# Reordering the Vector engine's work around the node-counting loop: lane one-hots built one chunk ahead, segment masks moved after the loop

A Trainium2 kernel in raw Bass, reviewed for correctness before it was run.

## The reference

~~~python
import numpy as np
import jax
import jax.numpy as jnp
def _softmax(x, axis=-1):
    return jax.nn.softmax(x, axis=axis)
def _gelu(x):
    return jax.nn.gelu(x, approximate=True)
def _silu(x):
    return jax.nn.silu(x)
def _sigmoid(x):
    return jax.nn.sigmoid(x)
def _layernorm(x, axis=-1, eps=1e-05):
    m = jnp.mean(x, axis=axis, keepdims=True)
    v = jnp.var(x, axis=axis, keepdims=True)
    return (x - m) / jnp.sqrt(v + eps)
def _scatter_add(tgt, idx, src, axis=0):
    return tgt.at[idx].add(src)
def _segment_sum(src, seg, n):
    return jax.ops.segment_sum(src, seg, n)
kernel_name = 'mk_gnn_resnorm_d2_gnn_r8_a79f28'
def setup_inputs(seed: int=0):
    np.random.seed(seed)
    _w = jnp.asarray
    def _rec_inputs():
        import jax
        import jax.numpy as jnp
        _gk = jax.random.key(seed)
        x = -0.000202 + 1 * jax.random.normal(jax.random.fold_in(_gk, 1), (12500, 64), jnp.float32)
        src = jax.random.randint(jax.random.fold_in(_gk, 2), (200000,), 0, 12500, jnp.int32)
        dst = jnp.minimum((12500 * jax.random.uniform(jax.random.fold_in(_gk, 3), (200000,)) ** 2.0).astype(jnp.int32), 99999)
        _o = jnp.argsort(dst, stable=True)
        src = src[_o]
        dst = dst[_o]
        edge_attr_16 = 0.000196303 + 1.00016 * jax.random.normal(jax.random.fold_in(_gk, 12), (200000, 16), jnp.float32)
        edge_attr_32 = -9.77346e-05 + 0.999888 * jax.random.normal(jax.random.fold_in(_gk, 13), (200000, 32), jnp.float32)
        return (x, src, dst, edge_attr_16, edge_attr_32)
    x, src, dst, edge_attr_16, edge_attr_32 = _rec_inputs()
    def _L0_gnn_setup():
        import jax, jax.numpy as jnp
        import numpy as np
        N, E = (12500, 200000)
        IN_DIM, OUT_DIM, EDGE_DIM, H = (64, 64, 16, 4)
        HD = OUT_DIM // H
        NEG_SLOPE = 0.2
        EPS_SOFTMAX = 1e-08
        EPS_LN = 1e-05
        key = jax.random.key(seed)
        ks = jax.random.split(key, 8)
        return {'x': jax.random.normal(ks[0], (N, IN_DIM), jnp.float32), 'edge_index': jax.random.randint(ks[1], (2, E), 0, N, jnp.int64 if jax.config.jax_enable_x64 else jnp.int32), 'edge_attr': jax.random.normal(ks[2], (E, EDGE_DIM), jnp.float32), 'W_node': jax.random.normal(ks[3], (IN_DIM, OUT_DIM), jnp.float32) / np.sqrt(IN_DIM), 'W_edge': jax.random.normal(ks[4], (EDGE_DIM, H), jnp.float32) / np.sqrt(EDGE_DIM), 'attn_src': jax.random.normal(ks[5], (H, HD), jnp.float32), 'attn_dst': jax.random.normal(ks[6], (H, HD), jnp.float32), 'ln_gamma': jnp.ones((OUT_DIM,), jnp.float32), 'ln_beta': jnp.zeros((OUT_DIM,), jnp.float32)}
    _L0_gnn_all = _L0_gnn_setup()
    _L0_gnn_in = {k: v for k, v in _L0_gnn_all.items() if k in ('W_node', 'W_edge', 'attn_src', 'attn_dst', 'ln_gamma', 'ln_beta')}
    del _L0_gnn_all
    def _L1_gnn_setup():
        import jax, jax.numpy as jnp
        import numpy as np
        N_NODES = 12500
        N_EDGES = 200000
        NODE_F = 64
        EDGE_F = 32
        OUT_F = 64
        HIDDEN = 2 * OUT_F
        IN_F = 2 * NODE_F + EDGE_F
        key = jax.random.key(seed)
        ks = jax.random.split(key, 8)
        nodes = jax.random.normal(ks[0], (N_NODES, NODE_F), dtype=jnp.float32)
        edges = jax.random.normal(ks[1], (N_EDGES, EDGE_F), dtype=jnp.float32)
        senders = jax.random.randint(ks[2], (N_EDGES,), 0, N_NODES, dtype=jnp.int32)
        receivers = jax.random.randint(ks[3], (N_EDGES,), 0, N_NODES, dtype=jnp.int32)
        W1 = jax.random.normal(ks[4], (IN_F, HIDDEN), dtype=jnp.float32) / np.sqrt(IN_F)
        b1 = jnp.zeros((HIDDEN,), dtype=jnp.float32)
        W2 = jax.random.normal(ks[5], (HIDDEN, OUT_F), dtype=jnp.float32) / np.sqrt(HIDDEN)
        b2 = jnp.zeros((OUT_F,), dtype=jnp.float32)
        Wn = jax.random.normal(ks[6], (NODE_F, OUT_F), dtype=jnp.float32) / np.sqrt(NODE_F)
        bn = jnp.zeros((OUT_F,), dtype=jnp.float32)
        return {'nodes': nodes, 'edges': edges, 'senders': senders, 'receivers': receivers, 'W1': W1, 'b1': b1, 'W2': W2, 'b2': b2, 'Wn': Wn, 'bn': bn}
    _L1_gnn_all = _L1_gnn_setup()
    _L1_gnn_in = {k: v for k, v in _L1_gnn_all.items() if k in ('W1', 'b1', 'W2', 'b2', 'Wn', 'bn')}
    del _L1_gnn_all
    return {'x': x, 'src': src, 'dst': dst, 'edge_attr_16': edge_attr_16, 'edge_attr_32': edge_attr_32, 'L0_gnn_W_node': _L0_gnn_in['W_node'], 'L0_gnn_W_edge': _L0_gnn_in['W_edge'], 'L0_gnn_attn_src': _L0_gnn_in['attn_src'], 'L0_gnn_attn_dst': _L0_gnn_in['attn_dst'], 'L0_gnn_ln_gamma': _L0_gnn_in['ln_gamma'], 'L0_gnn_ln_beta': _L0_gnn_in['ln_beta'], 'L1_gnn_W1': _L1_gnn_in['W1'], 'L1_gnn_b1': _L1_gnn_in['b1'], 'L1_gnn_W2': _L1_gnn_in['W2'], 'L1_gnn_b2': _L1_gnn_in['b2'], 'L1_gnn_Wn': _L1_gnn_in['Wn'], 'L1_gnn_bn': _L1_gnn_in['bn']}
def reference(x, src, dst, edge_attr_16, edge_attr_32, L0_gnn_W_node, L0_gnn_W_edge, L0_gnn_attn_src, L0_gnn_attn_dst, L0_gnn_ln_gamma, L0_gnn_ln_beta, L1_gnn_W1, L1_gnn_b1, L1_gnn_W2, L1_gnn_b2, L1_gnn_Wn, L1_gnn_bn):
    import jax
    import jax.numpy as jnp
    def _L0_gnn_ref(x, edge_index, edge_attr, W_node, W_edge, attn_src, attn_dst, ln_gamma, ln_beta):
        import jax, jax.numpy as jnp
        import numpy as np
        N, E = (12500, 200000)
        IN_DIM, OUT_DIM, EDGE_DIM, H = (64, 64, 16, 4)
        HD = OUT_DIM // H
        NEG_SLOPE = 0.2
        EPS_SOFTMAX = 1e-08
        EPS_LN = 1e-05
        n = x.shape[0]
        src, dst = (edge_index[0], edge_index[1])
        h = (x @ W_node).reshape(n, H, HD)
        a_src_node = jnp.einsum('nhd,hd->nh', h, attn_src)
        a_dst_node = jnp.einsum('nhd,hd->nh', h, attn_dst)
        e_score = edge_attr @ W_edge
        attn = a_src_node[src] + a_dst_node[dst] + e_score
        attn = jnp.where(attn >= 0, attn, NEG_SLOPE * attn)
        attn_max = jnp.zeros((n, H), attn.dtype).at[dst].max(attn)
        attn = jnp.exp(attn - attn_max[dst])
        attn_sum = jnp.zeros((n, H), attn.dtype).at[dst].add(attn)
        attn = attn / (attn_sum[dst] + EPS_SOFTMAX)
        msg = h[src] * attn[:, :, None]
        out = jnp.zeros((n, H, HD), h.dtype).at[dst].add(msg).reshape(n, OUT_DIM)
        y = out + h.reshape(n, OUT_DIM)
        mu = jnp.mean(y, axis=-1, keepdims=True)
        var = jnp.mean((y - mu) ** 2, axis=-1, keepdims=True)
        return (y - mu) * jax.lax.rsqrt(var + EPS_LN) * ln_gamma + ln_beta
    def _L1_gnn_ref(nodes, edges, senders, receivers, W1, b1, W2, b2, Wn, bn):
        import jax, jax.numpy as jnp
        import numpy as np
        N_NODES = 12500
        N_EDGES = 200000
        NODE_F = 64
        EDGE_F = 32
        OUT_F = 64
        HIDDEN = 2 * OUT_F
        IN_F = 2 * NODE_F + EDGE_F
        n_nodes = nodes.shape[0]
        sender_features = nodes[senders]
        receiver_features = nodes[receivers]
        concat = jnp.concatenate([sender_features, receiver_features, edges], axis=-1)
        h = jax.nn.relu(concat @ W1 + b1)
        messages = h @ W2 + b2
        aggregated = jax.ops.segment_sum(messages, receivers, num_segments=n_nodes)
        degree = jax.ops.segment_sum(jnp.ones((receivers.shape[0],), dtype=messages.dtype), receivers, num_segments=n_nodes)
        aggregated = aggregated / jnp.maximum(degree, 1.0)[:, None]
        new_nodes = aggregated + (nodes @ Wn + bn)
        return new_nodes
    edge_index = jnp.stack([src, dst])
    x = _layernorm(x + _L0_gnn_ref(x, edge_index, edge_attr_16, L0_gnn_W_node, L0_gnn_W_edge, L0_gnn_attn_src, L0_gnn_attn_dst, L0_gnn_ln_gamma, L0_gnn_ln_beta), axis=-1)
    x = _layernorm(x + _L1_gnn_ref(x, edge_attr_32, src, dst, L1_gnn_W1, L1_gnn_b1, L1_gnn_W2, L1_gnn_b2, L1_gnn_Wn, L1_gnn_bn), axis=-1)
    return x
_drawn_inputs = setup_inputs
def setup_inputs(seed=0):
    import zlib
    import numpy as np
    out = dict(_drawn_inputs(seed))
    spreads = {'L0_gnn_ln_gamma': (1.0, 0.2),
     'L0_gnn_ln_beta': (0.0, 0.1),
     'L1_gnn_b1': (0.0, 0.1),
     'L1_gnn_b2': (0.0, 0.1),
     'L1_gnn_bn': (0.0, 0.1)}
    factors = {}
    for name, (base, spread) in spreads.items():
        noise = np.random.default_rng([zlib.crc32(name.encode()), seed]).standard_normal(out[name].shape)
        drawn = base * np.exp(spread * noise) if base else spread * noise
        out[name] = jnp.asarray(drawn.astype(out[name].dtype))
    for name, factor in factors.items():
        out[name] = (out[name] * factor).astype(out[name].dtype)
    return out
~~~

## The kernel before

This version passed the check below.

Parts that the change does not touch are left out, as marked.

~~~python
from contextlib import ExitStack
import concourse.bass as bass
from concourse import mybir
F32 = mybir.dt.float32
BF16 = mybir.dt.bfloat16
I32 = mybir.dt.int32
ALU = mybir.AluOpType
ACT = mybir.ActivationFunctionType
AX = mybir.AxisListType
P = 128
N, E = 12500, 200000
D, H, HD = 64, 4, 16
F16, F32E = 16, 32
HID = 128
RECV = HID + D
SLOPE, EPS_SOFTMAX, EPS_LN = 0.2, 1e-8, 1e-5
LANE = 1568
NE = P * LANE
NB = 100
NP = P * NB
NC = 10
QUADS = [(0, 4), (4, 8), (8, NC)]
NPC = NC // 2
NK = NB // NC
REAL_Q = N // NB
ROW = D + 2 * H
ZCOL, MCOL = D, D + H
# ... lines 28 to 34 left out
BANK = 512
LOW = BANK - 1
HIGH = LANE - LOW
G1E = P // F32E
WEIGHT_DMAS_0, WEIGHT_DMAS_1 = 3, 9
XPARTS = 5
TABS = 4
ZERO_COLS = 2048
NOWHERE = 1 << 20
def build(nc, x, xT2, src, dst, e16g, e32g, W_node2, W_nodeT2, attn2, W_edge_bd, W1e_bd, W1n, gamma, beta,
          b1, W2, b2, bn, out):
    table0 = nc.dram_tensor("table0", (NP, ROW), F32).ap()
    dst_term = nc.dram_tensor("dst_term", (NE, H), F32).ap()
    rows0 = nc.dram_tensor("rows0", (NE, ROW), F32).ap()
    table1s = nc.dram_tensor("table1s", (NP, HID), F32).ap()
    table1d = nc.dram_tensor("table1d", (NP, HID), F32).ap()
    recv_term = nc.dram_tensor("recv_term", (NE, HID), F32).ap()
    rows1 = nc.dram_tensor("rows1", (NE, HID), F32).ap()
# ... lines 53 to 62 left out
    with ExitStack() as ctx:
        ctx.enter_context(nc.allow_non_contiguous_dma(reason="one column of the small tables: a few elements"))
        def sb(name, shape, dt=F32):
            return ctx.enter_context(nc.sbuf_tensor(name, shape, dt))
        def sem(name):
            return ctx.enter_context(nc.semaphore(name))
        ps = ctx.enter_context(nc.psum_tensor("ps", [P, 8, 512], F32))
# ... lines 70 to 139 left out
        LW = LANE + 2
# ... lines 141 to 177 left out
        PAIRS = NB // 2
# ... lines 179 to 230 left out
        TABG = [min(3, PAIRS - 3 * g) for g in range((PAIRS + 2) // 3)]
        COLS = [(c, min(BANK, LANE + 1 - c)) for c in range(0, LANE + 1, BANK)]
        @block.sync
        def _(sp):
            for a, b in ((wnT2[:, :], W_nodeT2), (acat[:, :], attn2), (w0[:, :], W_node2)):
                sp.dma_start(a, b).then_inc(weights_in, 16)
            for i in range(XPARTS):
                w = NB // 2 * P // XPARTS
                sp.dma_start(node_wide[:, i * w:i * w + w], xT2[:, i * w:i * w + w]).then_inc(xT_in[i], 16)
            sp.dma_start(dst_i, dst).then_inc(dst_in, 16)
            sp.wait_ge(cleared, 1)
            sp.dma_start(ends_i[0:P - 1, 1:2], dst[1:P, 0:1]).then_inc(nexts_in, 16)
# ... lines 243 to 338 left out
        def _(pool):
# ... lines 340 to 342 left out
            pool.memset(upto[:, 0:1], 0.0)
            pool.memset(ones[:, :], 1.0)
            pool.memset(ident[:, :], 0.0)
            pool.memset(eps[:, :], EPS_LN).then_inc(cleared, 1)
            pool.wait_ge(cleared, 2)
            pool.affine_select(out=ident[:, :], in_=ident[:, :], compare_op=ALU.not_equal, fill=1.0, base=0,
                               pattern=[[-1, P]], channel_multiplier=1)
            pool.affine_select(out=earlier[:, :], in_=ones[:, :], compare_op=ALU.is_gt, fill=0.0, base=0,
                               pattern=[[-1, P]], channel_multiplier=1)
            pool.iota(iota_q[:, :, :], pattern=[[1, NC], [NB, P]], base=0, channel_multiplier=0,
                      allow_small_or_imprecise_dtypes=True)
            pool.iota(node_id[:, :], pattern=[[1, NB]], base=0, channel_multiplier=NB, allow_small_or_imprecise_dtypes=True)
# ... lines 355 to 363 left out
            def gather0(slot):
                for u in range(C0):
                    pool.indirect_dma_start(G0[slot][:, u, :], None, table0,
                                            bass.IndirectOffsetOnAxis(ap=ix[slot][:, u:u + 1], axis=0)).then_inc(gathered0[slot], 16)
            for r in range(TABS):
                pool.wait_ge(tab_st[r], 16 * len(range(r, len(TABG), TABS)))
            pool.wait_ge(ends_ready, 1)
            pool.indirect_dma_start(lane_rows[:, :], None, table0,
                                    bass.IndirectOffsetOnAxis(ap=ends_i[:, 0:1], axis=0)).then_inc(lane_terms_in, 16)
            def gather_columns(lo, hi):
                for t in range(lo, hi):
                    slot, u = divmod(t, C0)
                    if u == 0:
                        pool.wait_ge(ix0_ready, slot + 1)
                    pool.indirect_dma_start(G0[slot][:, u, :], None, table0,
                                            bass.IndirectOffsetOnAxis(ap=ix[slot][:, u:u + 1], axis=0)).then_inc(gathered0[slot], 16)
            def scatter_terms(lo, hi):
                for b in range(lo, hi):
                    pool.indirect_dma_start(dst_term, bass.IndirectOffsetOnAxis(ap=start_idx[:, b:b + 1], axis=0),
                                            a_dst[:, b, :], None, bounds_check=NE - 1, oob_is_err=False).then_inc(terms_scattered, 16)
            gather_columns(0, C0)
            pool.wait_ge(terms_zeroed, 64)
# ... lines 386 to 405 left out
            def gather_last(r, rows, RG, done):
                for b in range(NC):
                    pool.indirect_dma_start(RG[r][:, b, :], None, rows,
                                            bass.IndirectOffsetOnAxis(ap=end_ix[r][:, b:b + 1], axis=0)).then_inc(done[r], 16)
            def scatter_first(r):
                for b in range(NC):
                    pool.indirect_dma_start(recv_term, bass.IndirectOffsetOnAxis(ap=start_ix[r][:, b:b + 1], axis=0),
                                            PDs[r][:, b, :], None, bounds_check=NE - 1, oob_is_err=False).then_inc(pds_scattered[r], 16)
            for par in range(2):
                pool.wait_ge(rows0_stored[par], 16 * (1 + K0 // 2 + (1 - par)))
# ... lines 416 to 442 left out
            def gather1(slot):
                for u in range(C1):
                    pool.indirect_dma_start(G1[slot][:, u, :], None, table1s,
                                            bass.IndirectOffsetOnAxis(ap=ix[slot][:, u:u + 1], axis=0)).then_inc(gathered1[slot], 16)
            for r in range(2):
                pool.wait_ge(pss_stored[r], 16 * (NK // 2 + 1))
                pool.wait_ge(pds_stored[r], 16 * (NK // 2 + 1))
            pool.indirect_dma_start(X1[3][:, C1 - 1, :], None, table1d,
                                    bass.IndirectOffsetOnAxis(ap=ends_i[:, 0:1], axis=0)).then_inc(lane_recv_in, 16)
            for slot in range(RING1):
                pool.wait_ge(ix1_ready, slot + 1)
                gather1(slot)
            pool.reg_mov(gather_turn, RING1 + 1)
            pool.reg_mov(free_turn, 1)
            with pool.Fori(0, K1 // RING1 - 1) as it:
                for slot in range(RING1):
                    pool.wait_ge(nodes_ready, 1)
                    pool.wait_ge(ix1_ready, gather_turn)
                    pool.wait_ge(relu_done, free_turn)
                    pool.reg_add(gather_turn, gather_turn, 1)
                    pool.reg_add(free_turn, free_turn, 1)
                    gather1(slot)
            for s in range(RING1):
                pool.wait_ge(rows1_stored[s], 16 * (K1 // RING1 + 1))
            for r in range(2):
                pool.wait_ge(end1_ix_ready, r + 1)
                gather_last(r, rows1, RG1, rg1_in)
            pool.reg_mov(gather_turn, 3)
            with pool.Fori(0, NK // 2 - 1) as it:
                for r in range(2):
                    pool.wait_ge(nodes_ready, 1)
                    pool.wait_ge(end1_ix_ready, gather_turn)
                    pool.reg_add(gather_turn, gather_turn, 1)
                    gather_last(r, rows1, RG1, rg1_in)
        @block.tensor
        def _(pe):
            def mm(out_, lhsT, rhs, start=True, stop=True):
                return pe.matmul(out_, lhsT, rhs, start=start, stop=stop)
            pe.wait_ge(weights_in, 16 * WEIGHT_DMAS_0)
            mm(ps[:, 7, 0:2 * H], wnT2[:, :], acat[:, :]).then_inc(fused_mm, 1)
            pe.wait_ge(fused_in, 1)
            for g, m in enumerate(TABG):
                if g >= 4:
                    pe.wait_ge(tab_out, g - 3)
                for j in range(m):
                    pair = 3 * g + j
                    if pair % (PAIRS // XPARTS) == 0:
                        pe.wait_ge(xT_in[pair // (PAIRS // XPARTS)], 16)
                    last = mm(ps[:, g % 4, j * 2 * ROW:(j + 1) * 2 * ROW], node_wide[:, pair * P:pair * P + P], w0[:, :])
                last.then_inc(tab_mm, 1)
            pe.wait_ge(seg_mm, 1)
            mm(ps[:, 7, 128:256], ones[:, :], below[:, 0, :]).then_inc(fused_mm, 1)
            pe.wait_ge(seg_mm, 2)
            pe.transpose(ps[:, 7, 256:384], same_seg[:, :], ident[:, :]).then_inc(fused_mm, 1)
            pe.wait_ge(seg_mm, 3)
            pe.wait_ge(tab_out, len(TABG))
            with pe.Fori(0, NK // 2) as it:
                for r in range(2):
                    pe.wait_ge(onehot_ready, it * 2 + (r + 1))
                    for b in range(NC):
                        pe.wait_ge(row_free[b % 2], it * (2 * NC) + (r * NC + b // 2 * 2 + 2))
                        for c, w in COLS:
                            o = ps[:, 4 * (b % 2) + c // BANK, 0:w]
                            mm(o, onehot[r][:, b, :], dst_hi[:, c:c + w], True, False)
                            last = mm(o, onehot[r][:, b, :], dst_lo[:, c:c + w], False, True)
                        last.then_inc(row_ready[b % 2], 1)
            for s in range(2):
                pe.wait_ge(row_free[s], NB + 2)
            def scores(c, par, it2):
                pe.wait_ge(e16_in[par], it2 * 16 + 16)
                pe.wait_ge(edge_mm_free, c + 1)
                for g in range(4):
                    last = mm(ps[:, par, 32 * g:32 * g + 32], edge_terms[par][:, g, :], we_bd[:, :])
                last.then_inc(edge_mm, 1)
            with pe.Fori(0, K0 // 2) as it:
                for par in range(2):
                    scores(it * 2 + par, par, it)
            scores(K0 - 1, 0, K0 // 2)
            for step in range(2):
                pe.wait_ge(carry_ready, step + 1)
                for h in range(H):
                    if step == 0:
                        last = mm(ps[:, 2, h * P:h * P + P], ones[:, :], big_a[:, h, :])
                    else:
                        last = pe.transpose(ps[:, 3, h * P:h * P + P], big_c[:, h, :], ident[:, :])
                last.then_inc(carry_mm, 1)
            pe.wait_ge(carry_ready, 3)
            tail = R0[0][:, C0 - 1, :]
            for h in range(H):
                mm(ps[:, 4, h * HD:h * HD + HD], big_b[:, h, :], tail[:, h * HD:h * HD + HD])
                last = mm(ps[:, 4, ZCOL + h:ZCOL + h + 1], big_b[:, h, :], tail[:, ZCOL + h:ZCOL + h + 1])
            last.then_inc(carry_mm, 1)
            pe.wait_ge(carry_ready, 4)
            def carry(k):
                pe.wait_ge(sel_ready, k + 1)
                pe.wait_ge(cc_ready, k + 1)
                for b in range(NC):
                    last = mm(ps[:, b // 5, (b % 5) * ROW:(b % 5 + 1) * ROW], carry_sel[:, b, :], carry0[:, :])
                last.then_inc(carried, 1)
            def project(k, r, next_carry):
                def turned(g):
                    pe.transpose(ps[:, 2 + (r + g) % 2, 0:P], x1c[r][:, 2 * g:2 * g + 2, :].rearrange("p a b -> p (a b)"),
                                 ident[:, :]).then_inc(x1T_mm, 1)
                pe.wait_ge(x1_ready, k + 1)
                turned(0)
                for g in range(NPC):
                    turn = (r + g) % 2
                    if g + 1 < NPC:
# ... lines 551 to 553 left out
                    for j in range(2):
                        last = mm(ps[:, 4 + turn, j * HID:(j + 1) * HID], x1T[turn], w1n[:, j, 0:HID])
                    last.then_inc(send_mm, 1)
                    pe.wait_ge(pds_out, k * NPC + (g + 1))
                    for j in range(2):
                        o = ps[:, 6 + turn, j * RECV:(j + 1) * RECV]
                        mm(o, x1T[turn], w1n[:, j, HID:HID + RECV], True, False)
                        last = mm(o, ones[0:1, :], bias_row[:, :], False, True)
                    last.then_inc(recv_mm, 1)
                    if g == 2 and next_carry:
# ... lines 564 to 575 left out
            def edge1(c, s, it):
                pe.wait_ge(e32_in[s], it * 16 + 16)
                pe.wait_ge(pre_ready, c + 1)
                for g in range(2):
                    last = mm(ps[:, 2 * s + g, :], edge_terms[s][:, g, :], w1e_bd[:, :])
                last.then_inc(edge1_mm, 1)
            with pe.Fori(0, K1 // RING1) as it:
# ... lines 583 to 585 left out
            pe.wait_ge(pre_ready, K1 + RING1)
            mm(ps[:, 0, 0:P], H1[(K1 - 1) % RING1][:, C1 - 1, :], same_segT[:, :]).then_inc(carry1_mm, 1)
            pe.wait_ge(carry1_cp, 1)
            mm(ps[:, 1, 0:D], rgT[0][:, 0:P], w2[:, :]).then_inc(carry1_mm, 1)
            pe.wait_ge(carry1_cp, 2)
            def node1(k, r, it):
                pe.wait_ge(rg1_in[r], it * (16 * NC) + 16 * NC)
                pe.wait_ge(rgT_ready, k * len(QUADS) + len(QUADS))
                for n, (lo, hi) in enumerate(QUADS):
                    for b in range(lo, hi):
                        last = pe.transpose(ps[:, 4 + n, (b - lo) * P:(b - lo + 1) * P], RG1[r][:, b, :], ident[:, :])
                    last.then_inc(rgT_mm, 1)
                pe.wait_ge(sel1_ready, k + 1)
                pe.wait_ge(agg_used, k + 1)
                for n, (lo, hi) in enumerate(QUADS):
                    pe.wait_ge(rgT_ready, k * len(QUADS) + (n + 1 + len(QUADS)))
                    for b in range(lo, hi):
                        o = ps[:, 2 * r + b // 5, (b % 5) * D:(b % 5 + 1) * D]
                        mm(o, rgT[n][:, (b - lo) * P:(b - lo + 1) * P], w2[:, :], True, False)
                        last = mm(o, carry_sel[:, b, :], carry1[:, :], False, True)
                last.then_inc(agg_mm, 1)
            with pe.Fori(0, NK // 2) as it:
# ... lines 608 to 610 left out
        def _(act):
            def ix_copy(slot, cols, width, ready):
                act.activation(ix[slot][:, 0:width], src_idx[:, cols], ACT.Copy).then_inc(ready, 1)
            for s in range(2):
                act.sem_inc(row_free[s], 1)
            act.sem_inc(pss_out, 2)
            act.sem_inc(cc_ready, 1)
            act.wait_ge(src_in, 16)
            for slot in range(RING0):
                ix_copy(slot, slice(slot * C0, slot * C0 + C0), C0, ix0_ready)
            act.wait_ge(ends_ready, 1)
            rows = [ps[:, 4 * i:4 * i + 4, :].rearrange("p a b -> p (a b)") for i in range(2)]
            with act.Fori(0, NB // 2) as j:
                for i in range(2):
                    act.wait_ge(row_ready[i], j + 1)
                    act.activation(junk_a[i][:, 0:HIGH], rows[i][:, BANK:LANE + 1], ACT.Sign, bias=node_half[:, bass.ds(j * 2 + i, 1)],
                                   scale=-1.0, accum_out=sign_sum[:, bass.ds(j * 2 + i, 1)]).then_inc(row_free[i], 1)
            def turn0(c, slot, copies):
# ... lines 629 to 637 left out
            for slot in range(RING1):
                ix_copy(slot, slice(slot * C1, slot * C1 + C1), C1, ix1_ready)
            act.wait_ge(carry_exp, 1)
            act.activation(big_c, big_b, ACT.Exp).then_inc(carry_exp, 1)
# ... lines 642 to 648 left out
            def project(k, r, pairs):
# ... lines 650 to 653 left out
                for g in pairs:
                    turn = (r + g) % 2
                    pair = slice(2 * g, 2 * g + 2)
                    if g == 0:
                        transposed(0)
# ... lines 659 to 674 left out
            def turn(k, r, it, last=False):
                act.wait_ge(e8_ready, k + 1)
                act.activation(f8, e8, ACT.Exp).then_inc(f8_ready, 1)
                if r is not None:
                    slots(k - 1, r, it)
                    project(k - 1, r, (0, 1, 2))
                root(k * 2, var_ready, std_ready)
                if not last:
                    carries_out(k + 1)
                if r is not None:
                    project(k - 1, r, (3, 4))
                root(k * 2 + 1, var_ready, std_ready)
            spare = act.alloc_register("spare")
            act.reg_mov(spare, 0)
            carries_out(0)
            turn(0, None, None)
            with act.Fori(0, NK // 2 - 1) as it:
                for r in range(2):
# ... lines 693 to 722 left out
        def _(dve):
            done = [0]
            def link(ins):
                done[0] += 1
                ins.then_inc(dv, 1)
                dve.wait_ge(dv, done[0])
            tt, ts, stt, scan = dve.tensor_tensor, dve.tensor_scalar, dve.scalar_tensor_tensor, dve.tensor_tensor_scan
            for s in range(2):
                dve.sem_inc(row_free[s], 1)
            dve.sem_inc(edge_mm_free, 2)
            dve.sem_inc(pds_out, 2)
            dve.sem_inc(cc_free, 1)
            dve.sem_inc(pre_ready, RING1)
            dve.sem_inc(agg_used, 2)
            dve.sem_inc(x1T_mm, NPC)
            dve.sem_inc(rgT_ready, len(QUADS))
            dve.memset(end_idx[:, NB:NB + 2 * NC], 0)
            dve.memset(R0[1][:, C0 - 1, :], 0.0).then_inc(rows0_ready, 1)
            dve.wait_ge(fused_mm, 1)
            dve.tensor_copy(w0[0:D, D:ROW], ps[0:D, 7, 0:2 * H])
            dve.tensor_copy(w0[D:2 * D, ROW + D:2 * ROW], ps[D:2 * D, 7, 0:2 * H]).then_inc(fused_in, 1)
            for g, m in enumerate(TABG):
                dve.wait_ge(tab_mm, g + 1)
                if g >= TABS:
                    dve.wait_ge(tab_st[g % TABS], 16 * (g // TABS))
                bank = ps[:, g % 4, 0:2 * m * ROW].rearrange("p (b c) -> p b c", c=ROW)
                dve.tensor_copy(a_dst[:, 6 * g:6 * g + 2 * m, :], bank[:, :, MCOL:ROW])
                dve.tensor_copy(tab0[g % TABS][:, 0:2 * m, :], bank).then_inc(tab_out, 1)
            dve.wait_ge(dst_in, 16)
            dve.wait_ge(nexts_in, 32)
            dve.wait_ge(consts, 1)
            dve.tensor_copy(ends_i[:, 0:1], dst_i[:, 0:1])
            link(dve.tensor_copy(ends_i[:, 3:4], dst_i[:, LANE - 1:LANE]))
            dve.tensor_copy(ends[:, 0:4], ends_i[:, :])
            link(dve.tensor_copy(ends[:, 4:5], ends_i[:, 0:1]))
            link(dve.memset(ends[0:1, 4:5], -1.0))
            link(tt(ends[:, 5:6], ends[:, 0:1], ends[:, 1:2], ALU.is_equal))
            link(stt(ends[:, 5:6], ends[:, 5:6], float(4 * NP), ends[:, 0:1], ALU.mult, ALU.add))
            for table, col in ((firsts, 5), (nexts, 1), (lows, 4)):
                ts(table[:, :], k10[:, :], ends[:, col:col + 1], -1.0, ALU.subtract, ALU.mult)
            link(ts(split_i, dst_i, 0xFF, None, ALU.bitwise_and))
            link(dve.tensor_copy(dst_lo[:, 1:LANE + 1], split_i))
            link(ts(split_i, dst_i, 0xFF00, None, ALU.bitwise_and))
            dve.tensor_copy(dst_hi[:, 1:LANE + 1], split_i)
            link(ts(node_half[:, :], node_id[:, :], 0.5, None, ALU.add))
            def lanes_hot(k, r):
                link(ts(below[:, :, :], iota_q[:, :, :], lows[:, k], None, ALU.is_ge))
                stt(onehot[r], iota_q[:, :, :], nexts[:, k], below[:, :, :], ALU.is_lt, ALU.mult).then_inc(onehot_ready, 1)
            lanes_hot(slice(0, 1), 0)
            link(dve.tensor_copy(node_half[:, 0:1], node_half[:, 0:1]))
            lanes_hot(slice(1, 2), 1)
            link(tt(same[:, 1:LANE], dst_i[:, 1:LANE], dst_i[:, 0:LANE - 1], ALU.is_equal))
            link(tt(same[:, 0:1], ends[:, 0:1], ends[:, 2:3], ALU.is_equal))
            ends_done = dve.tensor_copy(tmp_nb[:, 0:1], node_half[:, 0:1])
            ends_done.then_inc(ends_ready, 1)
            ts(below[:, 0, :], ident[:, :], ends[:, 3:4], None, ALU.mult).then_inc(seg_mm, 1)
            dve.wait_ge(fused_mm, 2)
            stt(same_seg[:, :], ps[:, 7, 128:256], ends[:, 0:1], earlier[:, :], ALU.is_equal, ALU.mult).then_inc(seg_mm, 1)
            dve.wait_ge(fused_mm, 3)
            dve.tensor_copy(same_segT[:, :], ps[:, 7, 256:384]).then_inc(seg_mm, 1)
            rows = [ps[:, 4 * i, :] for i in range(2)]
            STEPSC = 6
            with dve.Fori(0, NK // 2) as it:
                for r in range(2):
                    for b in range(NC):
                        col = it * (2 * NC) + (r * NC + b)
                        dve.wait_ge(row_ready[b % 2], it * NC + (r * NC // 2 + b // 2 + 1))
                        ts(junk_v[b % 2][:, 0:LOW], rows[b % 2][:, 1:BANK], node_id[:, bass.ds(col, 1)], 0.0, ALU.is_le, ALU.add,
                           accum_out=upto[:, bass.ds(col + 1, 1)])
                        ts(row_base[:, bass.ds(col, 1)], rows[b % 2][:, 0:1], float(LANE), HIGH / 2, ALU.mult,
                           ALU.add).then_inc(row_free[b % 2], 1)
                    for i in range(2):
                        dve.wait_ge(row_free[i], it * (2 * NC) + (r * NC + NC + 2))
                    counts = upto[:, bass.ds(it * (2 * NC) + (r * NC + 1), NC)]
                    before = upto[:, bass.ds(it * (2 * NC) + r * NC, NC)]
                    n = [0]
                    def step(ins):
                        n[0] += 1
                        ins.then_inc(dvc, 1)
                        dve.wait_ge(dvc, it * (2 * STEPSC) + (r * STEPSC + n[0]))
                    chunk_cols = bass.ds(it * (2 * NC) + r * NC, NC)
                    step(stt(counts, sign_sum[:, chunk_cols], 0.5, counts, ALU.mult, ALU.add))
                    step(tt(counts, counts, row_base[:, chunk_cols], ALU.add))
                    t10 = tmp_nb[:, 0:NC]
                    step(tt(t10, counts, before, ALU.subtract))
                    step(ts(t10, t10, 1.0, None, ALU.min))
                    step(ts(t10, t10, -float(NOWHERE), float(NOWHERE), ALU.mult, ALU.add))
                    tt(start_idx[:, bass.ds(it * (2 * NC) + r * NC, NC)], t10, before, ALU.add).then_inc(starts_ready, 1)
                    step(ts(below[:, :, :], iota_q[:, :, :], lows[:, bass.ds(it * 2 + (r + 2), 1)], None, ALU.is_ge))
                    stt(onehot[r], iota_q[:, :, :], nexts[:, bass.ds(it * 2 + (r + 2), 1)], below[:, :, :],
                        ALU.is_lt, ALU.mult).then_inc(onehot_ready, 1)
                    assert n[0] == STEPSC
            link(ts(tmp_nb[:, :], upto[:, 1:NB + 1], 1.0, 0.0, ALU.subtract, ALU.max))
            dve.tensor_copy(end_idx[:, 0:NB], tmp_nb[:, :]).then_inc(upto_ready, 1)
            dve.wait_ge(upto_ready, 1)
            dve.wait_ge(starts_ready, NK)
            dve.wait_ge(wraps_in, 16)
            link(tt(degree[:, :], upto[:, 1:NB + 1], upto[:, 0:NB], ALU.subtract))
            link(ts(has[:, :], degree[:, :], 1.0, None, ALU.min))
            link(ts(degree[:, :], degree[:, :], 1.0, None, ALU.max))
            link(dve.reciprocal(inv_deg[:, :], degree[:, :]))
            link(tt(inv_deg[:, :], inv_deg[:, :], has[:, :], ALU.mult))
            link(ts(tmp_nb[:, :], has[:, :], -float(NOWHERE), float(NOWHERE), ALU.mult, ALU.add))
            link(tt(tmp_nb[:, :], tmp_nb[:, :], upto[:, 0:NB], ALU.add))
            link(dve.tensor_copy(start_idx[:, 0:1], tmp_nb[:, 0:1]))
            dve.tensor_copy(end_ix[0][:, :], end_idx[:, 0:NC])
            link(dve.tensor_copy(end_ix[1][:, :], end_idx[:, NC:2 * NC]))
            dve.sem_inc(nodes_ready, 1)
            dve.sem_inc(end_ix_ready, 2)
            terms = node_wide[:, 0:LANE * H].rearrange("p (t h) -> p t h", h=H)
            dve.wait_ge(terms_in, 16)
            dve.wait_ge(lane_terms_in, 16)
            for h in range(H):
                last = scan(terms[:, :, h], same[:, :], terms[:, :, h], lane_rows[:, MCOL + h:MCOL + h + 1], ALU.mult, ALU.add)
            link(last)
            dve.wait_ge(rows0_ready, 1)
            def wide(ap, shape):
                return ap.to_broadcast(shape)
            def turn0(c, slot, it):
                par = slot % 2
                G, R, before = G0[slot], R0[par], R0[1 - par][:, C0 - 1, :]
                same_c = same[:, bass.ds(c * C0, C0)]
                M = R[:, :, MCOL:ROW]
                dve.wait_ge(gathered0[slot], it * (16 * C0) + 16 * C0)
                tt(score[:, :, :], G[:, :, D:D + H], terms[:, bass.ds(c * C0, C0), :], ALU.add).then_inc(dv0, 1)
                dve.wait_ge(dv0, c * 4 + 1)
                dve.wait_ge(edge_mm, c + 1)
                tt(score[:, :, :], score[:, :, :], ps[:, par, 0:C0 * H].rearrange("p (t h) -> p t h", h=H), ALU.add).then_inc(edge_mm_free, 1)
                dve.wait_ge(edge_mm_free, c + 3)
                stt(score[:, :, :], score[:, :, :], SLOPE, score[:, :, :], ALU.mult, ALU.max).then_inc(dv0, 1)
                dve.wait_ge(dv0, c * 4 + 2)
                dve.wait_ge(rows0_stored[par], it * 32 + (16 * (slot // 2) + 16))
                for h in range(H):
                    last = scan(R[:, :, MCOL + h], same_c, score[:, :, h], before[:, MCOL + h:MCOL + h + 1], ALU.mult, ALU.max)
                last.then_inc(dv0, 1)
                dve.wait_ge(dv0, c * 4 + 3)
                tt(expo[:, :, 0:H], score[:, :, :], M, ALU.subtract)
                tt(expo[:, 1:C0, H:2 * H], M[:, 0:C0 - 1, :], M[:, 1:C0, :], ALU.subtract)
                tt(expo[:, 0, H:2 * H], before[:, MCOL:ROW], M[:, 0, :], ALU.subtract).then_inc(expo_ready, 1)
                dve.wait_ge(wq_ready, c + 1)
                tt(wq[:, :, H:2 * H], wq[:, :, H:2 * H], wide(same_c.unsqueeze(2), [P, C0, H]), ALU.mult)
                feats = G[:, :, 0:D].rearrange("p t (h d) -> p t h d", d=HD)
                tt(feats, feats, wide(wq[:, :, 0:H].unsqueeze(3), [P, C0, H, HD]), ALU.mult).then_inc(dv0, 1)
                dve.wait_ge(dv0, c * 4 + 4)
                dve.wait_ge(rows0_ready, c + 1)
                for f in range(D):
                    scan(R[:, :, f], wq[:, :, H + f // HD], G[:, :, f], before[:, f:f + 1], ALU.mult, ALU.add)
                for h in range(H):
                    last = scan(R[:, :, ZCOL + h], wq[:, :, H + h], wq[:, :, h], before[:, ZCOL + h:ZCOL + h + 1], ALU.mult, ALU.add)
# ... lines 872 to 878 left out
            for h in range(H):
                last = ts(big_a[:, h, :], ident[:, :], tail[:, MCOL + h:MCOL + h + 1], None, ALU.mult)
            last.then_inc(carry_ready, 1)
            dve.wait_ge(carry_mm, 1)
            seg4 = wide(same_seg[:, :].unsqueeze(1), [P, H, P])
            link(tt(big_a, ps[:, 2, :].rearrange("p (h l) -> p h l", l=P), seg4, ALU.mult))
            link(dve.tensor_reduce(mc, big_a, AX.X, ALU.max))
# ... lines 886 to 893 left out
            def choose(k, ready):
                ts(carry_sel[:, :, :], iota_q[:, :, :], firsts[:, bass.ds(k, 1)], None, ALU.is_equal).then_inc(ready, 1)
            def norm(chain, turn, variance, std):
                chain(dve.tensor_reduce(mu, ya, AX.X, ALU.add))
                chain(ts(mu, mu, 1.0 / D, None, ALU.mult))
                chain(tt(ya, ya, wide(mu.unsqueeze(2), [P, NC, D]), ALU.subtract))
                chain(tt(sq, ya, ya, ALU.mult))
# ... lines 901 to 903 left out
            def chained(sem_, start, steps):
                n = [0]
                def chain(ins):
                    n[0] += 1
                    ins.then_inc(sem_, 1)
                    dve.wait_ge(sem_, start + n[0])
                def end():
                    assert n[0] == steps, n[0]
                return chain, end
            STEPS0 = 24
            def node0(k, r, it, first=False, more=True):
# ... lines 915 to 928 left out
                chain(tt(z1, z1, z2, ALU.add))
                chain(ts(z1, z1, EPS_SOFTMAX, None, ALU.add))
                chain(dve.reciprocal(z1, z1))
                chain(tt(z1, z1, wide(has[:, bass.ds(k * NC, NC)].unsqueeze(2), [P, NC, H]), ALU.mult))
# ... lines 933 to 937 left out
                chain(tt(heads(sq), heads(cc[:, :, 0:D]), wide(e8[:, :, H:2 * H].unsqueeze(3), [P, NC, H, HD]), ALU.mult))
                dve.sem_inc(cc_free, 1)
                ts(end_ix[r][:, :], end_idx[:, bass.ds(k * NC + 2 * NC, NC)], 1.0, None, ALU.mult).then_inc(end_ix_ready, 1)
                chain(tt(ya, ya, sq, ALU.add))
                chain(tt(ya, ya, hc[r][:, :, 0:D], ALU.add))
# ... lines 943 to 946 left out
                chain(tt(ya, ya, xc[r], ALU.add))
                dve.sem_inc(node0_used, 1)
                norm(chain, k * 2 + 1, var_ready, std_ready)
                if not first:
# ... lines 951 to 954 left out
            for j in range(2):
                own = w1n[D * j:D * j + D, j, 2 * HID:2 * HID + D]
                last = tt(own, own, ident[D * j:D * j + D, D * j:D * j + D], ALU.add)
            last.then_inc(own_term, 1)
            choose(0, sel_ready)
# ... lines 960 to 970 left out
            link(dve.memset(H1[RING1 - 1][:, C1 - 1, :], 0.0))
            dve.sem_inc(rows1_ready, 1)
            dve.wait_ge(lane_recv_in, 16)
            HOLDS, STEPS1 = C1, 2 * C1 - 1
            def turn1(c, s, it, start, first=False, final=False):
# ... lines 976 to 983 left out
                for u in range(C1):
                    if not final:
                        if u:
                            dve.wait_ge(dv1, start + (n - (0 if first else 1)))
                        stt(X[:, u, :], X[:, u - 1, :] if u else Xb[:, C1 - 1, :], same[:, bass.ds(c * C1 + u, 1)],
                            X[:, u, :], ALU.mult, ALU.add).then_inc(dv1, 1)
                        n += 1
                    if not first:
                        if u:
                            dve.wait_ge(dv1, start + (n - (0 if final else 1)))
                        a = stt(Hc[:, u, :], Hc[:, u - 1, :] if u else Hb[:, C1 - 1, :], same[:, bass.ds(c * C1 - C1 + u, 1)],
                                Hc[:, u, :], ALU.mult, ALU.add)
                        if u < C1 - 1:
# ... lines 997 to 1000 left out
                if final:
                    return
                assert n == (HOLDS if first else STEPS1)
                dve.wait_ge(dv1, start + n)
# ... lines 1005 to 1023 left out
            link(dve.tensor_copy(end_ix[1][:, :], end_idx[:, NC:2 * NC]))
            dve.sem_inc(end1_ix_ready, 2)
            dve.wait_ge(carry1_mm, 1)
            dve.tensor_copy(rgT[0][:, 0:P], ps[:, 0, 0:P]).then_inc(carry1_cp, 1)
# ... lines 1028 to 1030 left out
            def node1(k, r, it, more=True):
# ... lines 1032 to 1036 left out
                chain(tt(five(ya), ps[:, 2 * r:2 * r + 2, 0:5 * D].rearrange("p a (b d) -> p a b d", d=D),
                         wide(inv_deg[:, bass.ds(k * NC, NC)].rearrange("p (a b) -> p a b", b=5).unsqueeze(3), [P, 2, 5, D]), ALU.mult))
                dve.sem_inc(agg_used, 1)
                chain(tt(ya, ya, node_wide[:, bass.ds(k * (NC * D), NC * D)].rearrange("p (b d) -> p b d", d=D), ALU.add))
                norm(chain, k, var1_ready, std1_ready)
# ... lines 1042 to 1051 left out
def kernel(**inputs):
# ... lines 1053 to 1058 left out
    def grouped(v, per):
        f = v.shape[1]
        v = lanes(v, 0).reshape(P, LANE // per, per, f)
        return np.ascontiguousarray(v.transpose(2, 3, 1, 0).reshape(per * f, LANE // per, P))
    def placed(shape, blocks):
        m = np.zeros(shape, blocks[0][2].dtype)
        for row, col, v in blocks:
            m[row:row + v.shape[0], col:col + v.shape[1]] = v
        return m
    W1 = a["L1_gnn_W1"]
    arrays = {
# ... lines 1070 to 1076 left out
        "W_nodeT2_d": np.ascontiguousarray(np.tile(a["L0_gnn_W_node"].T, (1, 2))),
# ... lines 1078 to 1087 left out
    args = [nc.dram_tensor(n, v.shape, mybir.dt.from_np(v.dtype), kind="ExternalInput").ap() for n, v in arrays.items()]
    args.append(nc.dram_tensor("out_d", (N, D), F32, kind="ExternalOutput").ap())
# ... lines 1090 to 1092 left out
~~~

## The change

The counting loop should start sooner and keep TensorE fed. Only the first lane one-hot is now built before the loop. Each later one-hot is built inside the previous chunk, its lower bound at `b == 1` and its product at `b == 4`, so PE finds it ready at the chunk boundary. The `same` and `same_seg` masks, which counting does not need, move after the loop together with their two PE operations. `ends_ready` is raised as soon as `node_half` and the lane ends exist.

~~~diff
--- before.py
+++ after.py
@@ -489,13 +489,8 @@
                     if pair % (PAIRS // XPARTS) == 0:
                         pe.wait_ge(xT_in[pair // (PAIRS // XPARTS)], 16)
                     last = mm(ps[:, g % 4, j * 2 * ROW:(j + 1) * 2 * ROW], node_wide[:, pair * P:pair * P + P], w0[:, :])
                 last.then_inc(tab_mm, 1)
-            pe.wait_ge(seg_mm, 1)
-            mm(ps[:, 7, 128:256], ones[:, :], below[:, 0, :]).then_inc(fused_mm, 1)
-            pe.wait_ge(seg_mm, 2)
-            pe.transpose(ps[:, 7, 256:384], same_seg[:, :], ident[:, :]).then_inc(fused_mm, 1)
-            pe.wait_ge(seg_mm, 3)
             pe.wait_ge(tab_out, len(TABG))
             with pe.Fori(0, NK // 2) as it:
                 for r in range(2):
                     pe.wait_ge(onehot_ready, it * 2 + (r + 1))
@@ -507,8 +502,12 @@
                             last = mm(o, onehot[r][:, b, :], dst_lo[:, c:c + w], False, True)
                         last.then_inc(row_ready[b % 2], 1)
             for s in range(2):
                 pe.wait_ge(row_free[s], NB + 2)
+            pe.wait_ge(seg_mm, 1)
+            mm(ps[:, 7, 128:256], ones[:, :], below[:, 0, :]).then_inc(fused_mm, 1)
+            pe.wait_ge(seg_mm, 2)
+            pe.transpose(ps[:, 7, 256:384], same_seg[:, :], ident[:, :]).then_inc(fused_mm, 1)
             def scores(c, par, it2):
                 pe.wait_ge(e16_in[par], it2 * 16 + 16)
                 pe.wait_ge(edge_mm_free, c + 1)
                 for g in range(4):
@@ -764,28 +763,30 @@
             link(dve.tensor_copy(dst_lo[:, 1:LANE + 1], split_i))
             link(ts(split_i, dst_i, 0xFF00, None, ALU.bitwise_and))
             dve.tensor_copy(dst_hi[:, 1:LANE + 1], split_i)
             link(ts(node_half[:, :], node_id[:, :], 0.5, None, ALU.add))
+            dve.sem_inc(ends_ready, 1)
+            def not_before(k):
+                return ts(below[:, :, :], iota_q[:, :, :], lows[:, k], None, ALU.is_ge)
             def lanes_hot(k, r):
-                link(ts(below[:, :, :], iota_q[:, :, :], lows[:, k], None, ALU.is_ge))
                 stt(onehot[r], iota_q[:, :, :], nexts[:, k], below[:, :, :], ALU.is_lt, ALU.mult).then_inc(onehot_ready, 1)
+            link(not_before(slice(0, 1)))
             lanes_hot(slice(0, 1), 0)
-            link(dve.tensor_copy(node_half[:, 0:1], node_half[:, 0:1]))
-            lanes_hot(slice(1, 2), 1)
-            link(tt(same[:, 1:LANE], dst_i[:, 1:LANE], dst_i[:, 0:LANE - 1], ALU.is_equal))
-            link(tt(same[:, 0:1], ends[:, 0:1], ends[:, 2:3], ALU.is_equal))
-            ends_done = dve.tensor_copy(tmp_nb[:, 0:1], node_half[:, 0:1])
-            ends_done.then_inc(ends_ready, 1)
-            ts(below[:, 0, :], ident[:, :], ends[:, 3:4], None, ALU.mult).then_inc(seg_mm, 1)
-            dve.wait_ge(fused_mm, 2)
-            stt(same_seg[:, :], ps[:, 7, 128:256], ends[:, 0:1], earlier[:, :], ALU.is_equal, ALU.mult).then_inc(seg_mm, 1)
-            dve.wait_ge(fused_mm, 3)
-            dve.tensor_copy(same_segT[:, :], ps[:, 7, 256:384]).then_inc(seg_mm, 1)
             rows = [ps[:, 4 * i, :] for i in range(2)]
             STEPSC = 6
             with dve.Fori(0, NK // 2) as it:
                 for r in range(2):
+                    n = [0]
+                    def step(ins):
+                        n[0] += 1
+                        ins.then_inc(dvc, 1)
+                        dve.wait_ge(dvc, it * (2 * STEPSC) + (r * STEPSC + n[0]))
                     for b in range(NC):
+                        if b == 1:
+                            dve.wait_ge(onehot_ready, it * 2 + (r + 1))
+                            step(not_before(bass.ds(it * 2 + (r + 1), 1)))
+                        if b == 4:
+                            lanes_hot(bass.ds(it * 2 + (r + 1), 1), 1 - r)
                         col = it * (2 * NC) + (r * NC + b)
                         dve.wait_ge(row_ready[b % 2], it * NC + (r * NC // 2 + b // 2 + 1))
                         ts(junk_v[b % 2][:, 0:LOW], rows[b % 2][:, 1:BANK], node_id[:, bass.ds(col, 1)], 0.0, ALU.is_le, ALU.add,
                            accum_out=upto[:, bass.ds(col + 1, 1)])
@@ -794,24 +795,16 @@
                     for i in range(2):
                         dve.wait_ge(row_free[i], it * (2 * NC) + (r * NC + NC + 2))
                     counts = upto[:, bass.ds(it * (2 * NC) + (r * NC + 1), NC)]
                     before = upto[:, bass.ds(it * (2 * NC) + r * NC, NC)]
-                    n = [0]
-                    def step(ins):
-                        n[0] += 1
-                        ins.then_inc(dvc, 1)
-                        dve.wait_ge(dvc, it * (2 * STEPSC) + (r * STEPSC + n[0]))
                     chunk_cols = bass.ds(it * (2 * NC) + r * NC, NC)
                     step(stt(counts, sign_sum[:, chunk_cols], 0.5, counts, ALU.mult, ALU.add))
                     step(tt(counts, counts, row_base[:, chunk_cols], ALU.add))
                     t10 = tmp_nb[:, 0:NC]
                     step(tt(t10, counts, before, ALU.subtract))
                     step(ts(t10, t10, 1.0, None, ALU.min))
                     step(ts(t10, t10, -float(NOWHERE), float(NOWHERE), ALU.mult, ALU.add))
                     tt(start_idx[:, bass.ds(it * (2 * NC) + r * NC, NC)], t10, before, ALU.add).then_inc(starts_ready, 1)
-                    step(ts(below[:, :, :], iota_q[:, :, :], lows[:, bass.ds(it * 2 + (r + 2), 1)], None, ALU.is_ge))
-                    stt(onehot[r], iota_q[:, :, :], nexts[:, bass.ds(it * 2 + (r + 2), 1)], below[:, :, :],
-                        ALU.is_lt, ALU.mult).then_inc(onehot_ready, 1)
                     assert n[0] == STEPSC
             link(ts(tmp_nb[:, :], upto[:, 1:NB + 1], 1.0, 0.0, ALU.subtract, ALU.max))
             dve.tensor_copy(end_idx[:, 0:NB], tmp_nb[:, :]).then_inc(upto_ready, 1)
             dve.wait_ge(upto_ready, 1)
@@ -828,8 +821,16 @@
             dve.tensor_copy(end_ix[0][:, :], end_idx[:, 0:NC])
             link(dve.tensor_copy(end_ix[1][:, :], end_idx[:, NC:2 * NC]))
             dve.sem_inc(nodes_ready, 1)
             dve.sem_inc(end_ix_ready, 2)
+            dve.wait_ge(onehot_ready, NK + 1)
+            link(tt(same[:, 1:LANE], dst_i[:, 1:LANE], dst_i[:, 0:LANE - 1], ALU.is_equal))
+            link(tt(same[:, 0:1], ends[:, 0:1], ends[:, 2:3], ALU.is_equal))
+            ts(below[:, 0, :], ident[:, :], ends[:, 3:4], None, ALU.mult).then_inc(seg_mm, 1)
+            dve.wait_ge(fused_mm, 2)
+            stt(same_seg[:, :], ps[:, 7, 128:256], ends[:, 0:1], earlier[:, :], ALU.is_equal, ALU.mult).then_inc(seg_mm, 1)
+            dve.wait_ge(fused_mm, 3)
+            dve.tensor_copy(same_segT[:, :], ps[:, 7, 256:384]).then_inc(seg_mm, 1)
             terms = node_wide[:, 0:LANE * H].rearrange("p (t h) -> p t h", h=H)
             dve.wait_ge(terms_in, 16)
             dve.wait_ge(lane_terms_in, 16)
             for h in range(H):
~~~

## The check

The check is the build for the chip, then a run in the instruction-level simulator with its race detector on. The run must end, and the outputs must be finite and agree with the reference within bounds. The ways it can end:

A. it passes
B. a data race: two accesses to the same memory (SBUF, PSUM or DRAM) that nothing orders, a PSUM bank conflict among them
C. a semaphore race: a wait that different increments can meet, or an increment or clear that is not ordered with a wait and can change what the wait sees
D. deadlock or hang: instructions wait on each other for ever, whether the build finds the cycle, the simulator stops, or the run times out
E. NaN or inf turns up in an output or on the way
F. wrong values: finite, but they differ from the reference by more than the check allows
G. a read of memory that was never written or still holds another tile's data, or an access out of bounds
H. the build refuses the kernel: no space, an operand or instruction that the hardware rules do not allow, or a check of the builder such as low-precision accumulation
I. the chip stops the program with an error

## The review, before the run

**One-hot pipeline.** Chunk k = 2·it + r builds chunk k+1 into `onehot[1 - r]`, which is the right parity.
- `onehot_ready` gets 1 + 10 = 11 increments. PE waits for at most 10, and the new `dve.wait_ge(onehot_ready, NK + 1)` asks for 11.
- The highest table column is 8 + 1 + 1 = 10. The old code read column 11, so this is in range.
- Overwriting `onehot[1 - r]` at `b == 4` follows the `row_ready` wait of b = 3 in chunk k. PE is in order, so its chunk k-1 matmuls are done.
- `below` is written at `b == 1` after a wait for the previous `stt`, and read at `b == 4` after `step`. Safe.

**`dvc` counts.** There is one step at `b == 1` and five after the inner loop, six in all. This equals `STEPSC`, so the wait values match on every trip.

**PE and bank 7.** The counting loop uses bank 4 + 3 = 7. The moved matmul follows `pe.wait_ge(row_free[s], NB + 2)`, so ACT and DVE have finished reading.
- `seg_mm` and `fused_mm` alternate the two engines on bank 7.
- PE no longer waits for `seg_mm` 3. The next visible writer of bank 7 is `project`, behind `carry_ready`, which DVE raises after the `same_segT` copy. Ordered.

**Deadlock.** PE waits for `seg_mm` 1, which DVE raises after `upto_ready`, `starts_ready` and `wraps_in`. None of these visibly needs PE's later scores. No cycle found.

**`ends_ready`.** `sem_inc` follows a linked operation. `node_half` and `ends_i` are therefore complete when ACT and Pool proceed.

**Longer life of `dst_i`.** `same` is now computed from `dst_i` after counting, while gathers already run. The allocation is not shown. If `dst_i` is a view of a buffer filled during counting, that is a second hazard. The bounds and links of `same` itself are fine, and it is complete before the scans.

**`tmp_nb`, least trusted.** `t10 = tmp_nb[:, 0:NC]`. The last Vector instruction of a chunk is now `tt(start_idx[...], t10, before, ALU.add).then_inc(starts_ready, 1)`, and it reads `t10`. Nothing waits for it there.
- Between chunks this is safe. The next `t10` write follows `step(not_before(...))`, whose completion implies that the older `tt` completed.
- After chunk 9 no next chunk exists. The next Vector instruction is `link(ts(tmp_nb[:, :], upto[:, 1:NB + 1], ...))`, which overwrites columns 0 to 9. `link` waits only after issuing it, and `dve.wait_ge(starts_ready, NK)` comes later still.
- Formerly `step(ts(below...))` followed the `tt` in every chunk and waited on `dvc`. That closed this write-after-read without being written for it.

Both accesses are on one in-order engine, so the question is whether the checker demands an explicit order. The Trainium skill's page "VectorE: DVE Perf Modes" says the drain does not make a same-engine read-after-write safe. It does not settle write-after-read.

The code is better evidence. The old version carried a dummy `link(dve.tensor_copy(node_half[:, 0:1], node_half[:, 0:1]))` whose only visible use was to order the `stt` read of `below` before its next write. The new version guards the same kind of hazard with `onehot_ready` waits at `b == 1` and before `ts(below[:, 0, :], ...)`. No visible Vector-on-Vector overwrite goes unguarded in the old version. A checker that needs those guards would report `tmp_nb`. On silicon the values would probably be right, which makes wrong numbers less likely than a reported race.

**Numerics.** The formulas are unchanged. The surplus one-hot for column 10 is never used by PE.

Chances: A 29, B 60, C 2, D 3, E 1, F 2, G 1, H 2, I 0.

Forecast: B.

## The result

The version failed with a data race.

~~~text
RaceCondition: Single-core race (core 0)
WRITE(tmp_nb) without proper synchronization with prior op READ(tmp_nb) which is DVE instruction #335, but this WRITE is only synchronized with DVE instructions through #334.
Prior Instruction I-4511 : DVE TensorTensor out=[dt.int32@start_idx_set:R[DVE_tmp_4512][[100, 128], [1, 10]]] in=[dt.float32@tmp_nb_set:[[100, 128], [1, 10]], dt.float32@upto_set:R[DVE_tmp_4294][[101, 128], [1, 10]]] op=AluOpType.add  update:S[starts_ready]++1
Current Instruction I-4516 : DVE TensorScalarPtr out=[dt.float32@tmp_nb_set:[[100, 128], [1, 100]]] in=[dt.float32@upto_set+1:[[101, 128], [1, 100]], 1, 0] op0=AluOpType.subtract reverse0=False op1=AluOpType.max reverse1=False apply_transpose=False is_tensor_scalar_addr=False is_scalar_tensor_tensor=False is_tensor_tensor_scan=False negate_second_output=False  update:S[dv]++1
~~~

## The repair

A later version passed the same check. Against the failing version:

~~~diff
--- before.py
+++ after.py
@@ -799,22 +799,22 @@
                     chunk_cols = bass.ds(it * (2 * NC) + r * NC, NC)
                     step(stt(counts, sign_sum[:, chunk_cols], 0.5, counts, ALU.mult, ALU.add))
                     step(tt(counts, counts, row_base[:, chunk_cols], ALU.add))
                     t10 = tmp_nb[:, 0:NC]
                     step(tt(t10, counts, before, ALU.subtract))
                     step(ts(t10, t10, 1.0, None, ALU.min))
                     step(ts(t10, t10, -float(NOWHERE), float(NOWHERE), ALU.mult, ALU.add))
                     tt(start_idx[:, bass.ds(it * (2 * NC) + r * NC, NC)], t10, before, ALU.add).then_inc(starts_ready, 1)
                     assert n[0] == STEPSC
+            dve.wait_ge(starts_ready, NK)
             link(ts(tmp_nb[:, :], upto[:, 1:NB + 1], 1.0, 0.0, ALU.subtract, ALU.max))
             dve.tensor_copy(end_idx[:, 0:NB], tmp_nb[:, :]).then_inc(upto_ready, 1)
             dve.wait_ge(upto_ready, 1)
-            dve.wait_ge(starts_ready, NK)
             dve.wait_ge(wraps_in, 16)
             link(tt(degree[:, :], upto[:, 1:NB + 1], upto[:, 0:NB], ALU.subtract))
             link(ts(has[:, :], degree[:, :], 1.0, None, ALU.min))
             link(ts(degree[:, :], degree[:, :], 1.0, None, ALU.max))
             link(dve.reciprocal(inv_deg[:, :], degree[:, :]))
             link(tt(inv_deg[:, :], inv_deg[:, :], has[:, :], ALU.mult))
             link(ts(tmp_nb[:, :], has[:, :], -float(NOWHERE), float(NOWHERE), ALU.mult, ALU.add))
             link(tt(tmp_nb[:, :], tmp_nb[:, :], upto[:, 0:NB], ALU.add))
             link(dve.tensor_copy(start_idx[:, 0:1], tmp_nb[:, 0:1]))
~~~

## Which parts matter

Each of these was run through the same check:

- only the part of the repair at lines 808 to 808 (from `link(ts(tmp_nb[:, :], upto[:, 1:NB + 1], 1.0, 0.0, ALU.subtract, ALU.m`) of the failing version: passed the check
- only the part of the repair at lines 811 to 811 (from `dve.wait_ge(starts_ready, NK)`) of the failing version: failed with a data race, as before

## Why

The fault is a write-after-read on `tmp_nb` at the exit of the counting loop.

Inside the loop `t10 = tmp_nb[:, 0:NC]`. The last Vector instruction of a chunk is now `tt(start_idx[:, bass.ds(it * (2 * NC) + r * NC, NC)], t10, before, ALU.add).then_inc(starts_ready, 1)`, and it reads `t10`. It raises `starts_ready`, and no wait on that semaphore follows it in the loop.

After the loop comes `link(ts(tmp_nb[:, :], upto[:, 1:NB + 1], 1.0, 0.0, ALU.subtract, ALU.max))`. It writes all 100 columns of `tmp_nb`, the ten just read among them. `link` issues its instruction first and waits on `dv` afterwards, so it does not protect its own write. `dve.wait_ge(starts_ready, NK)`, which covers the reader, stands three lines further down.

In the message, the prior instruction is the `TensorTensor` add with `tmp_nb` as input and `update:S[starts_ready]++1`. The current one is the subtract and max with `update:S[dv]++1`. The add is Vector instruction #335, and the write is ordered only through #334. That fits the last wait before the write: the sixth `step`, the `ts(t10, t10, -float(NOWHERE), ...)` directly before the add.

Counting chunks as 2·it + r, the exposed read is the one of chunk 9, at it = 4 and r = 1. After every earlier chunk the next one runs `step(not_before(...))` at `b == 1`. That step issues after the add and waits for its own completion, before `t10` is written again. Chunk 9 has no successor.

The version before had `step(ts(below[:, :, :], ...))` after the add in every chunk. Its wait on `dvc` covered the add, so the loop exit was ordered as a by-product of building the next one-hot. The change moved that step to `b == 1`. There are still six steps per chunk, so `assert n[0] == STEPSC` holds and the `dvc` values stay right, while the position that closed the hazard is gone.

The line that cures it is the added `dve.wait_ge(starts_ready, NK)` before the `ts`. The loop makes 2 increments in each of 5 trips, so `starts_ready` reaches `NK` = 10 only when the last add is complete. With this part alone the version passed the check. It is a real ordering of the write after the read, not a way around the check.

Deleting the later `dve.wait_ge(starts_ready, NK)` alone left the data race as before. That deletion only drops a wait which the earlier copy makes redundant.

No other part of the change had to be altered. The moved masks, the early `ends_ready` and the one-hots built a chunk ahead all remain in the version that passed. The evidence does not settle how the two instructions overlap on silicon.

## On a chip

Whether it would do harm on a chip is not settled by what is shown. The Trainium skill's page "VectorE: DVE Perf Modes" says the drain does not make a same-engine read-after-write safe and reports stale reads, but gives no measurement of a write overtaking an earlier instruction's read. If the write did get ahead, `start_idx` for the last ten nodes of each partition could be wrong.

## The review in hindsight

The review forecast B and named the exact pair the tool reported, with `tmp_nb` as the place to trust least. Two steps decided it. One was asking what follows the last `tt` once `step(ts(below...))` no longer does, separately for chunks with a successor and for chunk 9. The other was seeing that "`link` waits only after issuing it, and `dve.wait_ge(starts_ready, NK)` comes later still".

The review left open whether the checker demands an explicit order for a same-engine overwrite. It judged this likely from the old code's dummy `link(dve.tensor_copy(node_half[:, 0:1], node_half[:, 0:1]))`, which had no other visible use than to order a read of `below`. That was sound inference from the text, and the run confirmed it. No real flaw shows in the argument.

## What to carry to other kernels

When an instruction with a completion wait is moved out of the tail of a loop body, list what that wait also ordered, and check the loop exit apart from the trip-to-trip case. Equal step counts show that the semaphore values still match; they do not show that each hazard is still covered. In this run the race detector reported a Vector instruction that overwrites what the Vector instruction just before it reads, with no wait on that reader's completion between them; the wait placed after the overwrite did not count.
